# A change to a kernel

A Trainium2 kernel in raw Bass. Each change is traced through the code before it is run; then its result is given, and at the end why.

## The inputs

From the reference program:

~~~python
kernel_name = 'mk_audio_tower_d1_tok_audfeat256_r4_620835'
~~~

The reference program's inputs, by name, type and shape:

~~~text
x: float32 [128, 64, 750]
L0_tok_w: float32 [1, 64]
L0_tok_b: float32 [1]
L0_attn_Q: float32 [8, 32, 64]
L0_attn_K: float32 [8, 32, 64]
L0_attn_VO: float32 [8, 64, 64]
L0_ffn_hl_w: float32 [4, 16, 64]
L0_ffn_hl_b: float32 [4, 16]
L0_ffn_wq: float32 [4, 4, 16, 16]
L0_ffn_wk: float32 [4, 16, 16]
L0_ffn_wv: float32 [4, 16, 16]
L0_ffn_gate_w: float32 [4, 4, 64]
L0_ffn_gate_b: float32 [4, 4]
L0_ffn_ln_g: float32 [16]
L0_ffn_ln_b: float32 [16]
L0_ffn_fc1_w: float32 [16, 16]
L0_ffn_fc1_b: float32 [16]
L0_ffn_fc2_w: float32 [16, 16]
L0_ffn_fc2_b: float32 [16]
L0_ffn_fnorm_g: float32 [16]
L0_ffn_fnorm_b: float32 [16]
L0_ffn_fgate_w: float32 [4, 64]
~~~

## The kernel

This version passes the check below. Parts that the changes do not touch are left out, as marked.

~~~python
from contextlib import ExitStack
import concourse.bass as bass
from concourse import mybir
F32 = mybir.dt.float32
BF16 = mybir.dt.bfloat16
ALU = mybir.AluOpType
ACT = mybir.ActivationFunctionType
AX = mybir.AxisListType
NBATCH, NFEAT, NTIME = 128, 64, 750
KW = 8
NTOK = -(-NTIME // KW)
TP = 96
HEADS, RANK = 8, 32
NH, NE, HD = 4, 4, 16
QB = 32
WIDTH = [QB, 2 * QB, NTOK]
# ... lines 17 to 21 left out
def positive(v):
    return not isinstance(v, int) or v > 0
def exists(m, total):
    return not isinstance(m, int) or 0 <= m < total
def bcast(ap, axis, n):
    ap = ap.unsqueeze(axis)
    shape = list(ap.shape)
    shape[axis] = n
    return ap.broadcast_to(shape)
def audio_tower(nc, x, tok_w, tok_b, attn_q, attn_k, attn_vo, hl_w, hl_b, wq, wk, wv, gate_w, gate_b,
                ln_g, ln_b, fc1_w, fc1_b, fc2_w, fc2_b, fnorm_g, fnorm_b, fgate_w, out):
    with ExitStack() as ctx:
        def sb(name, shape, dt=F32):
            return ctx.enter_context(nc.sbuf_tensor(name, shape, dt))
        def sem(name):
            return ctx.enter_context(nc.semaphore(name))
        psum = ctx.enter_context(nc.psum_tensor("psum", [128, 8, 512], F32))
        ident_w = sb("ident_w", [128, 130])
        ident = ident_w[:, 0:128]
        neg_half = sb("neg_half", [TP, 16])
# ... lines 42 to 48 stand in the diff
        zeroed2 = sem("zeroed2")
        zeroed3 = sem("zeroed3")
        zeroed4 = sem("zeroed4")
        pool_own = sem("pool_own")
        consts_ready = sem("consts_ready")
        tok_loaded = sem("tok_loaded")
# ... lines 55 to 69 stand in the diff
        tok_maxed = sem("tok_maxed")
        tok_shifted = sem("tok_shifted")
# ... lines 72 to 79 left out
        h_pooled = sem("h_pooled")
        x_pairs = x.rearrange("(p two) f t -> p (two f) t", two=2)
# ... lines 82 to 104 stand in the diff
        ln_rstd = sem("ln_rstd")
        ln_done = sem("ln_done")
        at_turned = sem("at_turned")
        at_xT = sem("at_xT")
        at_projected = sem("at_projected")
        at_q = sem("at_q")
        at_scored = sem("at_scored")
        at_maxed = sem("at_maxed")
        at_shifted = sem("at_shifted")
        at_exped = sem("at_exped")
        at_summed = sem("at_summed")
        at_inverted = sem("at_inverted")
        at_normed = sem("at_normed")
        at_pturned = sem("at_pturned")
        at_pT = sem("at_pT")
        at_mixed = sem("at_mixed")
        at_cT = sem("at_cT")
        at_out = sem("at_out")
        at_added = sem("at_added")
# ... lines 124 to 139 stand in the diff
        wvT = sb("wvT", [HD, NH, HD])
        m_s = sb("m_s", [HD, NH, NE, HD])
        aq = sb("aq", [NFEAT + 1, NE, NH, 32])
        wsx = sb("wsx", [NFEAT + 1, NH, 32])
        wtok = sb("wtok", [NFEAT + 1, 2, NH, HD])
        gT = sb("gT", [128, 2, NH * NE])
# ... lines 146 to 149 left out
        b1 = sb("b1", [NFEAT, 1])
# ... lines 151 to 161 left out
        q3 = sb("q3", [128, 2, 4, NJ, NE, QB])
        va = sb("va", [TP, 2, 4, NH, 32])
        nz = sb("nz", [TP, 2, 4, NH, HD])
        resid = sb("resid", [TP, NH, HD])
# ... lines 166 to 175 stand in the diff
        gs = sb("gs", [TP, 2, 16])
        gr = sb("gr", [TP, 2, 16])
        yy = sb("yy", [TP, 2, 256])
        st = sb("st", [TP, 2, 2, 4, 16])
# ... lines 180 to 186 stand in the diff
        fo = sb("fo", [TP, 2, 256])
# ... lines 188 to 190 left out
        fm = sb("fm", [TP, 2, 4])
        fs = sb("fs", [TP, 2, 4])
        fr = sb("fr", [TP, 2, 4])
        ho = sb("ho", [TP, 2, 256])
        names3 = """ff_loaded w_made w_read ln3_stat ln3_agg ln3_var ln3_rstd ln3_done f_turned f_xT f_sx f_diag
            f_tok f_va f_q f_qc f_resid s_scored s_maxed s_shifted s_exped p_turned p_copied p_mixed c_copied c_turned c_inv c_normed
            c_guarded r0_turned r0_copied r0_gated g_added g_maxed g_shifted g_exped g_summed g_inv g_gs g_mul g_sum
            y_made y_sum y_cent y_sq y_var y_eps y_rstd y_mul y_gam fx_made r1_fxt r1_fxc r1_fc1 r1_hx h_masked r1_fc2 t_made z_made
            z_sum z_cent z_sq z_var z_eps z_rstd z_mul z_gam fo_made r1_fot r1_foc r1_fl fl_maxed fl_shifted fl_exped
            fl_summed fl_inv fl_w fo_mul ho_made causal_set"""
        S = {n: sem(n) for n in names3.split()}
# ... lines 202 to 208 left out
        F_ = psum[:, 0, :]
        def front_bank(g, e):
            return psum[:, (e + 1) % 4 if isinstance(g, int) and g == 0 else 0, 0:4 * TP]
        SJ = [psum[:, 2, NH * WIDTH[1]:NH * (WIDTH[1] + WIDTH[0])].rearrange("p (n u) -> p n u", n=NH),
              psum[:, 2, 0:NH * WIDTH[1]].rearrange("p (n u) -> p n u", n=NH),
              psum[:, 1, 0:NH * WIDTH[2]].rearrange("p (n u) -> p n u", n=NH)]
        CT = psum[:, 5, 0:NE * TP]
# ... lines 216 to 222 left out
        def _(sp):
# ... lines 224 to 267 left out
            for g2 in range(2):
                sp.wait_ge(out_done[g2], 16 * NQUAD // 2)
        @block.gpsimd
        def _(pool):
            pool.memset(ident_w[:, :], 0.0).then_inc(zeroed, 1)
            pool.memset(neg_half[:, :], -0.5).then_inc(zeroed, 1)
            pool.memset(xs[:, :, NTIME:NTOK * KW], 0.0).then_inc(zeroed, 1)
# ... lines 275 to 278 left out
            pool.affine_select(out=ident, in_=ident, compare_op=ALU.not_equal, fill=1.0,
# ... lines 280 to 286 stand in the diff
                pool.wait_ge(x_weighted_a, p + 1)
                pool.tensor_tensor(w[:, 0:4, :], w[:, 0:4, :], w[:, 4:8, :], ALU.add).then_inc(x_fold, 1)
            def tokens(q):
                for v in range(V1):
                    fold(q, v)
            tokens(0)
            with pool.Fori(1, NPAIR // V1) as q:
                tokens(q)
            def ln_power(g):
                pool.wait_ge(ln_var, g + 1)
# ... lines 297 to 315 stand in the diff
            cA = causA[:, :].rearrange("p (e t) -> p e t", e=NE)
            pool.affine_select(out=cA, in_=cA, compare_op=ALU.not_equal, fill=1.0, base=0,
                               pattern=[[0, NE], [-1, QB]], channel_multiplier=1).then_inc(causal_set, 1)
# ... lines 319 to 327 stand in the diff
            def guard(m, v, g):
                pool.wait_ge(c_normed, m + 1)
                pool.wait_ge(f_va, g + 1)
                o = o3[:, v // 4, v % 4, :, :, :]
                pool.tensor_tensor(o, o, bcast(nz[:, v // 4, v % 4, :, :], 2, NE), ALU.mult).then_inc(c_guarded, 1)
            def gates(g, g2):
                pool.wait_ge(g_inv, g + 1)
                e = ge[:, g2, :].rearrange("p (a e) -> p a e", e=NE)
                pool.tensor_tensor(e, e, bcast(gr[:, g2, :], 2, NE), ALU.mult).then_inc(g_gs, 1)
                pool.wait_ge(g_gs, g + 1)
                o = o3[:, g2, :, :, :, :].rearrange("p b n e d -> p (b n e) d")
                pool.tensor_tensor(o, o, bcast(ge[:, g2, :], 2, HD), ALU.mult).then_inc(g_mul, 1)
            def norm_square(g, g2, k, cent, sq):
                pool.wait_ge(cent, g + 1)
                pool.tensor_tensor(ysq[:, g2, k, :], yc[:, g2, k, :], yc[:, g2, k, :], ALU.mult).then_inc(sq, 1)
# ... lines 343 to 367 left out
            def experts(q):
                for v in range(V2):
# ... lines 370 to 396 left out
                    if v % 4 == 3 and exists(g + 2, NQUAD):
# ... lines 398 to 407 stand in the diff
            experts(3)
            with pool.Fori(4, NBATCH // V2 - 1) as q:
# ... lines 410 to 413 left out
        def _(pe):
            def turn(q, v):
# ... lines 416 to 420 left out
                for k in range(KW):
                    mm = pe.matmul(turned(v % 2)[:, k, 0:130], xs[:, v, k:NTOK * KW:KW], ident_w[:, :],
                                   start=True, stop=True)
                mm.then_inc(x_turned, 1)
# ... lines 425 to 430 left out
            with pe.Fori(1, NPAIR // V1) as q:
                tokens(q)
# ... lines 433 to 442 stand in the diff
                for e in range(NE):
                    c = HD * (NE * n + e)
                    mm = pe.matmul(psum[0:HD, 1, c:c + HD], wq_s[:, n, e, :], wk_s[:, n, :], start=True, stop=True)
            mm.then_inc(w_made, 1)
            pe.wait_ge(w_read, 1)
            for n in range(NH):
                pe.matmul(psum[0:NFEAT + 1, 1, 64 * n:64 * n + 64], whl[:, n, :], m_s[:, n, :, :].rearrange("p e d -> p (e d)"),
                          start=True, stop=True)
                pe.matmul(psum[0:NFEAT + 1, 2, HD * n:HD * n + HD], whl[:, n, :], wvT[:, n, :], start=True, stop=True)
                mm = pe.matmul(psum[0:NFEAT + 1, 2, 64 + HD * n:64 + HD * n + HD], whl[:, n, :], ident[0:HD, 0:HD],
                               start=True, stop=True)
# ... lines 454 to 538 stand in the diff
                    pe.wait_ge(f_qc, 4 * g)
                pe.wait_ge(ln3_done, g + 1)
                pe.transpose(F_[:, 0:TP], xn3[:, 0:2, :].rearrange("p b f -> p (b f)"), ident[0:TP, 0:TP])
                for b in range(1, 4):
                    mm = pe.transpose(F_[0:NFEAT, TP * b:TP * b + TP], xn3[:, b, :], ident[0:TP, 0:TP])
                mm.then_inc(f_turned, 1)
# ... lines 545 to 640 left out
            def experts(q):
                for v in range(V2):
# ... lines 643 to 692 left out
                    if v % 4 == 1 and more:
                        front_tok(g + 1, f2)
                    rest(19)
                    if v % 4 == 2 and more:
                        front_q(g + 1, f2, 1)
                    if v % 4 == 3 and more:
# ... lines 699 to 714 stand in the diff
            experts(3)
            with pe.Fori(4, NBATCH // V2 - 1) as q:
# ... lines 717 to 720 left out
        def _(act):
# ... lines 722 to 736 left out
            def store_h(q, v):
# ... lines 738 to 740 left out
                for b in range(2):
                    ins = act.activation(h[0:NTOK, bass.ds(2 * V1 * q + (2 * v + b), 1), :].rearrange("p o f -> p (o f)"),
                                         x_sum[0:NTOK, v, NFEAT * b:NFEAT * (b + 1)], ACT.Copy,
                                         scale=tok_r[0:NTOK, v, b:b + 1])
                ins.then_inc(h_pooled, 1)
            def tokens(q):
                for v in range(V1):
                    exp_tok(q, v)
                    weigh(q, v)
                    if exists(V1 * q + v - 2, NPAIR):
                        store_h(q if v > 1 else q - 1, (v - 2) % V1)
            tokens(0)
# ... lines 753 to 759 stand in the diff
            act.wait_ge(w_made, 2)
            act.activation(aq[:, :, :, 0:HD].rearrange("p e n d -> p n e d"),
                           psum[0:NFEAT + 1, 1, 0:256].rearrange("p (n e d) -> p n e d", n=NH, e=NE), ACT.Copy).then_inc(w_read, 1)
            act.activation(wtok[:, :, :, :].rearrange("p a n d -> p (a n d)"), psum[0:NFEAT + 1, 2, 0:128], ACT.Copy).then_inc(w_read, 1)
# ... lines 764 to 820 stand in the diff
            def front_diag(g, g2):
                act.wait_ge(f_sx, g + 1)
                for n in range(NH):
                    rows = slice(32 * n, 32 * n + 32)
                    ins = act.activation(sxd[rows, g2, :, n, :], F_[rows, 0:4 * TP].rearrange("p (b t) -> p b t", b=4)[:, :, 0:NTOK],
                                         ACT.Copy)
                ins.then_inc(f_diag, 1)
            def front_q(g, g2, e):
                act.wait_ge(f_q, 4 * g + e + 1)
                act.activation(q3[:, g2, :, :, e, :], front_bank(g, e).rearrange("p (b j t) -> p b j t", b=4, j=NJ),
                               ACT.Copy).then_inc(f_qc, 1)
# ... lines 832 to 846 left out
            def experts(q):
                for v in range(V2):
# ... lines 849 to 887 left out
                    if v % 4 == 1 and exists(G13, NQUAD):
                        g2 = (v - 13) // 4 % 2
                        act.wait_ge(r1_fc1, G13 + 1)
                        act.activation(hx[:, g2, :], R1[0:NFEAT, 0:4 * TP], ACT.Relu, bias=b1[:, :]).then_inc(r1_hx, 1)
# ... lines 892 to 897 left out
                    if v % 4 == 2 and more:
                        front_q(g + 1, f2, 1)
                    if v % 4 == 3 and more:
                        front_q(g + 1, f2, 3)
# ... lines 902 to 910 stand in the diff
            experts(0)
# ... lines 912 to 914 left out
            with act.Fori(4, NBATCH // V2 - 1) as q:
# ... lines 916 to 919 left out
        def _(dve):
            def shift_tok(q, v):
# ... lines 922 to 924 left out
                dve.tensor_scalar(s, turned(v2)[:, :, 128:130], tokb[0:NTOK, :], None, ALU.add).then_inc(tok_scored, 1)
# ... lines 926 to 930 left out
            def weigh(q, v):
# ... lines 932 to 938 left out
                dve.tensor_tensor(xw[0:NTOK, v2, 0:KD, :].rearrange("p k (b f) -> p k b f", b=2),
                                  turned(v2)[:, 0:KD, 0:128].rearrange("p k (b f) -> p k b f", b=2),
                                  bcast(e.rearrange("p (k b) -> p k b", b=2)[:, 0:KD, :], 3, NFEAT), ALU.mult).then_inc(x_weighted, 1)
# ... lines 942 to 944 left out
                dve.reciprocal(tok_r[0:NTOK, v, :], tok_l[0:NTOK, v2, :]).then_inc(tok_inverted, 1)
            def sum_tok(q, v):
                p, v2 = V1 * q + v, v % 2
                dve.wait_ge(x_fold, p + 1)
                dve.tensor_reduce(x_sum[0:NTOK, v, :], xw[0:NTOK, v2, 0:4, :].rearrange("p k c -> p c k"), AX.X,
                                  ALU.add).then_inc(x_summed, 1)
            def tokens(q):
                for v in range(V1):
                    shift_tok(q, v)
# ... lines 954 to 962 stand in the diff
            dve.memset(aq[:, :, :, :], 0.0).then_inc(zeroed3, 1)
# ... lines 964 to 966 left out
            dve.memset(va[:, :, :, :, HD:32], 1.0).then_inc(zeroed4, 1)
# ... lines 968 to 970 left out
            tokens(0)
# ... lines 972 to 978 stand in the diff
                        ins = dve.bn_stats(ln_bn[:, b, :], h[:, bass.ds(4 * g + b, 1), :].rearrange("p o f -> p (o f)"))
# ... lines 980 to 1045 stand in the diff
                    ins = dve.bn_stats(l3_bn[:, b, :], h[:, bass.ds(4 * g + b, 1), :].rearrange("p o f -> p (o f)"))
                ins.then_inc(ln3_stat, 1)
                dve.wait_ge(ln3_stat, g + 1)
                dve.memset(spot[:, :], 0.0)
                for b in range(4):
                    ins = dve.bn_aggr(l3_mv[:, b, :], l3_bn[:, b, :])
                ins.then_inc(ln3_agg, 1)
                dve.wait_ge(ln3_agg, g + 1)
                dve.tensor_scalar(l3_ve[:, 0:4], l3_mv[:, 0:4, 1], EPS_LN, None, ALU.add).then_inc(ln3_var, 1)
# ... lines 1055 to 1156 left out
            def experts(q):
                for v in range(V2):
# ... lines 1159 to 1201 left out
                    if v % 4 == 3 and exists(g + 2, NQUAD):
# ... lines 1203 to 1215 stand in the diff
            experts(2)
            experts(3)
            with dve.Fori(4, NBATCH // V2 - 1) as q:
# ... lines 1219 to 1239 left out
~~~

## The check

Each version is built for the chip and then run in the instruction-level simulator with its race detector on. The run must end, and the outputs must be finite and agree with the reference within bounds. A version can fail by a data race, a semaphore race, a deadlock, NaN or inf, wrong values, a read of memory that it has not written, or a refusal by the build. The simulator fills memory that was never written with NaN and refuses most reads of bytes that still belong to an earlier tile. The race detector takes semaphore waits and drains, with what follows from them, as order. Queue order serves between TensorE's matmuls and transposes, except in the row-tile case below; on another engine it does not order a compute instruction's write after an earlier compute instruction's read, whatever the distance. It also counts as data races, when nothing orders them, two engines on one PSUM bank and 32-partition quadrant, reads included; two matmuls from different row tiles of one tiling mode into one bank and quadrant; and two Pool instructions in which different Q7 cores both read or both write the same 16 partitions, the cores being counted from each operand's start partition. A wait on an engine's compute instruction covers its earlier compute instructions. Most reads of SBUF or PSUM bytes last written under another tensor's name are refused, padding included.

## Change 1, to the kernel above

~~~diff
--- before.py
+++ after.py
@@ -42,7 +42,7 @@
         tokb = sb("tokb", [TP, 1])
         q_w = sb("q_w", [RANK, HEADS, NFEAT])
         k_w = sb("k_w", [RANK, HEADS, NFEAT])
-        g_w = sb("g_w", [128, HEADS * NFEAT])
+        g_w = sb("g_w", [128, 2, 128])
         vo_w = sb("vo_w", [128, HEADS // 2, NFEAT])
         h = sb("h", [TP, NBATCH, NFEAT])
         zeroed = sem("zeroed")
@@ -55,15 +55,12 @@
         attn_loaded = sem("attn_loaded")
         NPAIR = NBATCH // 2
         V1 = 4
-        xs = sb("xs", [128, V1, NTOK * KW])
         tok_s = sb("tok_s", [TP, 2, 2 * KW])
         tok_m = sb("tok_m", [TP, 2, 2])
         tok_d = sb("tok_d", [TP, 2, 2 * KW])
         tok_e = sb("tok_e", [TP, 2, 2 * KW])
         tok_l = sb("tok_l", [TP, 2, 2])
         tok_r = sb("tok_r", [TP, V1, 2])
-        xw = sb("xw", [TP, 2, KW, 128])
-        x_sum = sb("x_sum", [TP, V1, 128])
         x_loaded = [sem(f"x_loaded{i}") for i in range(V1)]
         x_turned = sem("x_turned")
         tok_scored = sem("tok_scored")
@@ -82,23 +79,27 @@
         def turned(v2):
             return psum[0:NTOK, 4 * v2:4 * v2 + 4, :].rearrange("p a (two c) -> p (a two) c", two=2)
         V2 = 8
+        V4 = 4
         NQUAD = NBATCH // 4
         HP = HEADS // 2
         NT = 3
+        TB = 32
         ln_bn = sb("ln_bn", [TP, 4, 6])
         ln_mv = sb("ln_mv", [TP, 4, 2])
         ln_ve = sb("ln_ve", [TP, 4])
         ln_rs = sb("ln_rs", [TP, 4])
         spot = sb("spot", [1, 1])
-        xn = sb("xn", [TP, 2, 4, 2, NFEAT])
-        xT = sb("xT", [128, 2, 4, 2, NTOK])
-        qs = sb("qs", [128, 2, 4, HP, TP])
-        mx = sb("mx", [128, 2, NT, 2])
-        pl = sb("pl", [128, 2, NT, 2])
-        pr = sb("pr", [128, 4, NT, 2])
-        pu = sb("pu", [128, 4, NT, 2, NTOK])
-        pT = sb("pT", [NTOK, 2, HP * TP])
-        cT = sb("cT", [128, 2, HP, TP])
+        xc = sb("xc", [TP, 4, NFEAT])
+        xn = sb("xn", [TP, V4, 4, 2, NFEAT])
+        xT = sb("xT", [128, 2, 4, TP])
+        kp = sb("kp", [128, 2, 4, HP, TP])
+        mx = sb("mx", [128, NT, 2, HP])
+        pl = sb("pl", [128, NT, 2, HP])
+        pr = sb("pr", [128, NT, 2, HP])
+        pu = sb("pu", [128, NT, 2, HP, NTOK])
+        pT = sb("pT", [NTOK, 2, 2, HP, NT, 4, TB])
+        cT = sb("cT", [128, 4, HP, TP])
+        ln_cent = sem("ln_cent")
         ln_stat = sem("ln_stat")
         ln_agg = sem("ln_agg")
         ln_var = sem("ln_var")
@@ -124,16 +125,27 @@
         g_made = sem("g_made")
         g_ready = sem("g_ready")
         at_Q = psum[:, 0, 0:4 * TP].rearrange("p (b t) -> p b t", b=4)
-        def at_S(v):
-            s = psum[:, 1 + 2 * (v % 2):3 + 2 * (v % 2), :].rearrange("p a (two c) -> p (a two) c", two=2)
-            return s[:, 0:NT, 0:2 * NTOK]
-        def at_proj(g, hp):
-            bank = hp if isinstance(g, int) and g == 0 else 0
-            return psum[:, bank, 0:4 * TP].rearrange("p (b t) -> p b t", b=4)[:, :, 0:NTOK]
-        at_P = psum[0:NTOK, 5, 0:NT * 128]
-        at_C = psum[:, 6, 0:HP * TP]
-        at_O = psum[0:TP, 7, 0:NFEAT]
+        def at_proj(half):
+            return psum[:, 7 * half, 0:4 * TP].rearrange("p (b t) -> p b t", b=4)
+        def at_bank(slot, par):
+            return psum[:, 1 + 2 * slot + par, 0:HP * NTOK]
+        def at_S(slot):
+            return psum[:, 1 + 2 * slot:3 + 2 * slot, 0:HP * NTOK].rearrange("p a (h u) -> p a h u", h=HP)
+        def at_P(ring):
+            return psum[0:NTOK, 5 + ring, :]
+        def at_C(ring):
+            return psum[:, 5 + ring, 0:HP * TP]
+        def at_O(half):
+            return psum[0:TP, 6, 0:2 * NFEAT]
+        with ExitStack() as early:
+            xs = early.enter_context(nc.sbuf_tensor("xs", [128, V1, NTOK * KW], F32))
+            xw = early.enter_context(nc.sbuf_tensor("xw", [TP, 2, KW, 128], F32))
+            x_sum = early.enter_context(nc.sbuf_tensor("x_sum", [TP, V1, 128], F32))
         NJ = 3
+        pT3 = sb("pT3", [NTOK, NH, NE, NJ, QB])
+        o3 = sb("o3", [TP, 2, 4, NH, NE, HD])
+        oT = sb("oT", [128, 2, 4, TP])
+        fxT = sb("fxT", [NFEAT, 2, 4 * TP])
         whl = sb("whl", [HD, NH, NFEAT + 1])
         wq_s = sb("wq_s", [HD, NH, NE, HD])
         wk_s = sb("wk_s", [HD, NH, HD])
@@ -166,10 +178,7 @@
         mx3 = sb("mx3", [128, 2, NJ, NH])
         pu3 = sb("pu3", [128, 2, NH, NJ, NTOK])
         ct3 = sb("ct3", [128, NE, TP])
-        pT3 = sb("pT3", [NTOK, NH, NE, NJ, QB])
         r3 = sb("r3", [TP, 2, NH * NE])
-        o3 = sb("o3", [TP, 2, 4, NH, NE, HD])
-        oT = sb("oT", [128, 2, 4, TP])
         gl = sb("gl", [TP, 2, 64])
         ge = sb("ge", [TP, 2, 64])
         gm = sb("gm", [TP, 2, 16])
@@ -180,7 +189,6 @@
         yc = sb("yc", [TP, 2, 2, 256])
         ysq = sb("ysq", [TP, 2, 2, 256])
         fx = sb("fx", [TP, 2, 256])
-        fxT = sb("fxT", [NFEAT, 2, 4 * TP])
         hx = sb("hx", [NFEAT, 2, 4 * TP])
         hxm = sb("hxm", [NFEAT + 1, 2, 4 * TP])
         ft = sb("ft", [TP, 2, 256])
@@ -280,7 +288,7 @@
                                base=0, pattern=[[-1, 128]], channel_multiplier=1).then_inc(pool_own, 1)
             pool.wait_ge(pool_own, 1)
             pool.memset(h[64:TP, :, :], 0.0).then_inc(zeroed2, 1)
-            pool.wait_ge(zeroed2, 4)
+            pool.wait_ge(zeroed2, 1)
             def fold(q, v):
                 p, w = V1 * q + v, xw[0:NTOK, v % 2, :, :]
                 pool.wait_ge(x_weighted, p + 1)
@@ -297,19 +305,36 @@
                 if positive(g):
                     pool.wait_ge(ln_done, g)
                 pool.tensor_tensor(ln_rs[:, 0:4], ln_ve[:, 0:4], neg_half[:, 0:4], ALU.pow).then_inc(ln_rstd, 1)
-            def norm_p(m, v):
-                pool.wait_ge(at_inverted, m + 1)
-                p = pu[:, v % 4, :, :, :].rearrange("p a b u -> p (a b) u")
-                pool.tensor_tensor(p, p, bcast(pr[:, v % 4, :, :].rearrange("p a b -> p (a b)"), 2, NTOK),
+            def ln_apply(g, r):
+                pool.wait_ge(ln_agg, g + 1)
+                pool.tensor_tensor(xc[:, :, :], h[:, bass.ds(4 * g, 4), :], bcast(ln_mv[:, :, 0], 2, NFEAT),
+                                   ALU.subtract).then_inc(ln_cent, 1)
+                pool.wait_ge(ln_cent, g + 1)
+                pool.wait_ge(ln_rstd, g + 1)
+                if positive(4 * (g - V4)):
+                    pool.wait_ge(at_mixed, 4 * (g - V4) + 4)
+                elif not isinstance(g, int) or g == V4:
+                    pool.wait_ge(at_mixed, 4)
+                for a in range(2):
+                    ins = pool.tensor_tensor(xn[:, r, :, a, :], xc[:, :, :], bcast(ln_rs[:, :], 2, NFEAT), ALU.mult)
+                ins.then_inc(ln_done, 1)
+            def norm_p(s, j):
+                pool.wait_ge(at_inverted, s + 1)
+                p = pu[:, j, :, :, :].rearrange("p a b u -> p (a b) u")
+                pool.tensor_tensor(p, p, bcast(pr[:, j, :, :].rearrange("p a b -> p (a b)"), 2, NTOK),
                                    ALU.mult).then_inc(at_normed, 1)
-            def attention(q):
-                for v in range(V2):
-                    m, g = V2 * q + v, 2 * q + v // 4
-                    if exists(m - 1, NBATCH):
-                        norm_p(m - 1, (v - 1) % V2)
-                    if v % 4 == 0 and exists(g + 1, NQUAD):
-                        ln_power(g + 1)
-            ln_power(0)
+            def attention(g, r):
+                for j in range(NT):
+                    s = NT * g + j
+                    if exists(s - 1, NT * NQUAD):
+                        norm_p(s - 1, (j - 1) % NT)
+                    if j == 1 and exists(g + 2, NQUAD):
+                        ln_power(g + 2)
+                    if j == 2 and exists(g + 2, NQUAD):
+                        ln_apply(g + 2, (r + 2) % V4)
+            for g in range(2):
+                ln_power(g)
+                ln_apply(g, g)
             pool.memset(causA[:, :], 0.0).then_inc(causal_set, 1)
             pool.memset(causB[:, :, :], 0.0).then_inc(causal_set, 1)
             pool.wait_ge(causal_set, 2)
@@ -319,9 +344,11 @@
             pool.affine_select(out=causB[:, :, :], in_=causB[:, :, :], compare_op=ALU.is_ge, fill=MASKED, base=0,
                                pattern=[[0, NH], [-1, QB]], channel_multiplier=1).then_inc(causal_set, 1)
             pool.wait_ge(causal_set, 4)
-            attention(0)
-            with pool.Fori(1, NBATCH // V2 - 1) as q:
-                attention(q)
+            for r in range(V4):
+                attention(r, r)
+            with pool.Fori(1, NQUAD // V4 - 1) as q:
+                for r in range(V4):
+                    attention(V4 * q + r, r)
             def power3(g):
                 pool.wait_ge(ln3_var, g + 1)
                 pool.tensor_tensor(l3_rs[:, 0:4], l3_ve[:, 0:4], neg_half[:, 0:4], ALU.pow).then_inc(ln3_rstd, 1)
@@ -398,10 +425,13 @@
                         power3(g + 2)
                     for s in (12, 18, 21, 8, 11, 17):
                         rest(s)
+            for r in range(V4 - 1):
+                attention(NQUAD - V4 + r, r)
             power3(0)
             power3(1)
-            attention(NBATCH // V2 - 1)
-            attention(NBATCH // V2)
+            attention(NQUAD - 1, V4 - 1)
+            attention(NQUAD, 0)
+            attention(NQUAD + 1, 1)
             experts(0)
             experts(1)
             experts(2)
@@ -433,10 +463,13 @@
             pe.wait_ge(x_weighted, NPAIR - 1)
             pe.wait_ge(x_weighted_a, NPAIR - 1)
             pe.wait_ge(attn_loaded, 16 * 4)
-            pe.wait_ge(zeroed2, 4)
-            for hd in range(HEADS):
-                mm = pe.matmul(psum[0:NFEAT, 0, NFEAT * hd:NFEAT * (hd + 1)], q_w[:, hd, :], k_w[:, hd, :],
-                               start=True, stop=True)
+            pe.wait_ge(zeroed2, 1)
+            for half in range(2):
+                for i in range(2):
+                    for par in range(2):
+                        hd = 2 * (2 * i + half) + par
+                        mm = pe.matmul(psum[64 * half:64 * half + 64, 0, 64 * (2 * i + par):64 * (2 * i + par) + 64],
+                                       k_w[:, hd, :], q_w[:, hd, :], start=True, stop=True)
             mm.then_inc(g_made, 1)
             pe.wait_ge(ff_loaded, FF_LOADS)
             for n in range(NH):
@@ -454,85 +487,119 @@
             mm.then_inc(w_made, 1)
             pe.wait_ge(w_read, 4)
             pe.wait_ge(g_ready, 1)
-            def turn_x(g, g2):
+            def turn_x(g, r):
                 pe.wait_ge(ln_done, g + 1)
                 if positive(4 * g):
                     pe.wait_ge(at_q, 4 * g)
                 for b in range(4):
-                    mm = pe.transpose(at_Q[:, b, :], xn[:, g2, b, :, :].rearrange("p a f -> p (a f)"), ident[0:TP, 0:TP])
+                    mm = pe.transpose(at_Q[:, b, :], xn[:, r, b, :, :].rearrange("p a f -> p (a f)"), ident[0:TP, 0:TP])
                 mm.then_inc(at_turned, 1)
-            def project(g, g2, hp):
-                if hp == 0:
+            def project(g, r, i):
+                if i == 0:
                     pe.wait_ge(at_xT, g + 1)
-                elif positive(g):
-                    pe.wait_ge(at_q, 4 * g + hp)
-                pe.matmul(at_proj(g, hp), g_w[:, 128 * hp:128 * (hp + 1)], xT[:, g2, :, 0, :],
-                          start=True, stop=True).then_inc(at_projected, 1)
-            def score(m, g, v):
-                b, g2 = v % 4, v // 4
+                else:
+                    pe.wait_ge(at_q, 4 * g + 2)
+                for half in range(2):
+                    rows = slice(64 * half, 64 * half + 64)
+                    mm = pe.matmul(at_proj(half), g_w[rows, i, :], xT[rows, r % 2, :, :], start=True, stop=True)
+                mm.then_inc(at_projected, 1)
+            def score(g, r, j):
+                s = NT * g + j
+                if j == 0:
+                    pe.wait_ge(at_q, 4 * g + 4)
+                if positive(s - 1):
+                    pe.wait_ge(at_shifted, s - 1)
+                pe.wait_ge(g_ready, 1)
+                for b in range(4):
+                    for par in range(2):
+                        rows = slice(64 * par, 64 * par + 64)
+                        mm = pe.matmul(at_bank((r + j) % 2, par)[TB * b:TB * b + TB, :],
+                                       xT[rows, r % 2, b, TB * j:TB * j + TB], kp[rows, r % 2, b, :, 0:NTOK],
+                                       start=True, stop=True)
+                mm.then_inc(at_scored, 1)
+            def turn_p(s, j, par, ring):
+                pe.wait_ge(at_normed, s + 1)
+                if positive(2 * s + par - 1):
+                    pe.wait_ge(at_pT, 2 * s + par - 1)
+                for hp in range(HP):
+                    mm = pe.transpose(at_P(ring)[:, 128 * hp:128 * hp + 128], pu[:, j, par, hp, :], ident)
+                mm.then_inc(at_pturned, 1)
+            def mix(g, r, b, ring):
                 if b == 0:
-                    pe.wait_ge(at_q, 4 * g + 4)
-                if positive(m - 1):
-                    pe.wait_ge(at_shifted, m - 1)
-                q = qs[:, g2, b, :, :].rearrange("p a t -> p (a t)")
-                for t in range(NT):
-                    mm = pe.matmul(at_S(v)[:, t, :], q[:, 128 * t:128 * (t + 1)],
-                                   xT[:, g2, b, :, :].rearrange("p a u -> p (a u)"), start=True, stop=True)
-                mm.then_inc(at_scored, 1)
-            def turn_p(m, v, par):
-                pe.wait_ge(at_normed, m + 1)
-                if positive(2 * m + par):
-                    pe.wait_ge(at_pT, 2 * m + par)
-                for t in range(NT):
-                    mm = pe.transpose(at_P[:, 128 * t:128 * (t + 1)], pu[:, v % 4, t, par, :], ident)
-                mm.then_inc(at_pturned, 1)
-            def mix(m, v, par):
-                pe.wait_ge(at_pT, 2 * m + par + 1)
-                if par == 0 and positive(m):
-                    pe.wait_ge(at_cT, m)
-                pe.matmul(at_C[64 * par:64 * par + 64, :], xn[0:NTOK, v // 4, v % 4, 0, :], pT[:, par, :],
-                          start=True, stop=True).then_inc(at_mixed, 1)
-            def give_out(m, v):
-                pe.wait_ge(at_cT, m + 1)
-                if positive(m):
-                    pe.wait_ge(at_added, m)
-                for hp in range(HP):
-                    mm = pe.matmul(at_O, cT[:, v % 2, hp, :], vo_w[:, hp, :], start=(hp == 0), stop=(hp == HP - 1))
+                    pe.wait_ge(at_pT, 2 * NT * g + 2 * NT)
+                elif b == 1 and exists(g + 1, NQUAD):
+                    pe.wait_ge(at_pT, 2 * NT * g + 2 * NT + 1)
+                elif b == 2:
+                    pe.wait_ge(at_cT, 4 * g + 2)
+                elif b == 3:
+                    pe.wait_ge(at_cT, 4 * g + 1)
+                    if exists(g + 1, NQUAD):
+                        pe.wait_ge(at_pT, 2 * NT * g + 2 * NT + 2)
+                for par in range(2):
+                    mm = pe.matmul(at_C(ring)[64 * par:64 * par + 64, :], xn[0:NTOK, r, b, 0, :],
+                                   pT[:, r % 2, par, :, :, b, :], start=True, stop=True)
+                mm.then_inc(at_mixed, 1)
+            def give_out(g, half):
+                pe.wait_ge(at_cT, 4 * g + 4)
+                if half == 1:
+                    pe.wait_ge(at_added, 2 * g + 1)
+                for b in (2 * half, 2 * half + 1):
+                    for hp in range(HP):
+                        mm = pe.matmul(at_O(half)[:, NFEAT * (b % 2):NFEAT * (b % 2) + NFEAT], cT[:, b, hp, :], vo_w[:, hp, :],
+                                       start=(hp == 0), stop=(hp == HP - 1))
                 mm.then_inc(at_out, 1)
-            def attention(q):
-                for v in range(V2):
-                    m, g, g2 = V2 * q + v, 2 * q + v // 4, (v // 4 + 1) % 2
-                    more = exists(g + 1, NQUAD)
-                    v2, v3 = (v - 2) % V2, (v - 3) % V2
-                    if exists(m - 2, NBATCH):
-                        turn_p(m - 2, v2, 0)
-                    if v % 4 == 3 and more:
-                        project(g + 1, g2, 1)
-                    if exists(m, NBATCH):
-                        score(m, g, v)
-                    if exists(m - 2, NBATCH):
-                        turn_p(m - 2, v2, 1)
-                    if v % 4 == 2 and more:
-                        turn_x(g + 1, g2)
-                    if v % 4 == 3 and more:
-                        project(g + 1, g2, 2)
-                    if exists(m - 3, NBATCH):
-                        give_out(m - 3, v3)
-                    if v % 4 == 2 and more:
-                        project(g + 1, g2, 0)
-                    if v % 4 == 3 and more:
-                        project(g + 1, g2, 3)
-                    if exists(m - 2, NBATCH):
-                        mix(m - 2, v2, 0)
-                        mix(m - 2, v2, 1)
+            def attention(g, r):
+                more, now, before, past = (exists(g + d, NQUAD) for d in (1, 0, -1, -2))
+                s, r1, b1 = NT * g, (r + 1) % V4, (r - 1) % V4
+                if now:
+                    score(g, r, 0)
+                if more:
+                    turn_x(g + 1, r1)
+                if before:
+                    turn_p(s - 2, 1, 0, 0)
+                if past:
+                    give_out(g - 2, 0)
+                if before:
+                    if past:
+                        pe.wait_ge(at_cT, 4 * (g - 2) + 4)
+                    turn_p(s - 2, 1, 1, 0)
+                if more:
+                    project(g + 1, r1, 0)
+                if now:
+                    score(g, r, 1)
+                if past:
+                    give_out(g - 2, 1)
+                if before:
+                    turn_p(s - 1, 2, 0, 0)
+                if more:
+                    project(g + 1, r1, 1)
+                if before:
+                    if past:
+                        pe.wait_ge(at_added, 2 * (g - 2) + 2)
+                    turn_p(s - 1, 2, 1, 1)
+                if now:
+                    score(g, r, 2)
+                    turn_p(s, 0, 0, 0)
+                if before:
+                    mix(g - 1, b1, 0, 1)
+                    mix(g - 1, b1, 1, 0)
+                if now:
+                    if before:
+                        pe.wait_ge(at_cT, 4 * (g - 1) + 1)
+                    turn_p(s, 0, 1, 1)
+                if before:
+                    mix(g - 1, b1, 2, 0)
+                    mix(g - 1, b1, 3, 1)
             turn_x(0, 0)
-            for hp in range(HP):
-                project(0, 0, hp)
+            for i in range(2):
+                project(0, 0, i)
             pe.wait_ge(x_weighted, NPAIR)
             pe.wait_ge(x_weighted_a, NPAIR)
-            attention(0)
-            with pe.Fori(1, NBATCH // V2 - 1) as q:
-                attention(q)
+            for r in range(V4):
+                attention(r, r)
+            with pe.Fori(1, NQUAD // V4 - 1) as q:
+                for r in range(V4):
+                    attention(V4 * q + r, r)
             pe.wait_ge(causal_set, 4)
             def front_turn(g, g2):
                 if positive(g):
@@ -699,16 +766,18 @@
                         front_q(g + 1, f2, 3)
                     if exists(m - 1, NBATCH):
                         mix3(m - 1, (v - 1) % V2)
-            attention(NBATCH // V2 - 1)
+            for r in range(V4):
+                attention(NQUAD - V4 + r, r)
             pe.wait_ge(at_q, HP * NQUAD)
             front_turn(0, 0)
-            attention(NBATCH // V2)
+            attention(NQUAD, 0)
             front_sx(0, 0)
+            attention(NQUAD + 1, 1)
             front_tok(0, 0)
-            pe.wait_ge(at_shifted, NBATCH)
+            pe.wait_ge(at_shifted, NT * NQUAD)
             for e in range(NE):
                 front_q(0, 0, e)
-            pe.wait_ge(at_added, NBATCH)
+            pe.wait_ge(at_added, 2 * NQUAD)
             experts(0)
             experts(1)
             experts(2)
@@ -753,7 +822,8 @@
             with act.Fori(1, NPAIR // V1) as q:
                 tokens(q)
             act.wait_ge(g_made, 1)
-            act.activation(g_w[0:NFEAT, :], psum[0:NFEAT, 0, :], ACT.Copy, scale=float(NFEAT) ** -0.5).then_inc(g_ready, 1)
+            act.activation(g_w[:, :, :].rearrange("p i c -> p (i c)"), psum[:, 0, 0:256], ACT.Copy,
+                           scale=float(NFEAT) ** -0.5).then_inc(g_ready, 1)
             act.wait_ge(w_made, 1)
             act.activation(m_s[:, :, :, :].rearrange("p n e d -> p (n e d)"), psum[0:HD, 1, 0:256], ACT.Copy,
                            scale=float(HD) ** 0.5).then_inc(w_read, 1)
@@ -764,57 +834,69 @@
             act.activation(wsx[:, :, 0:HD], psum[0:NFEAT + 1, 2, 64:128].rearrange("p (n d) -> p n d", n=NH), ACT.Copy).then_inc(w_read, 1)
             store_h(NPAIR // V1 - 1, V1 - 2)
             store_h(NPAIR // V1 - 1, V1 - 1)
-            def copy_xT(g, g2):
+            def copy_xT(g, r):
                 act.wait_ge(at_turned, g + 1)
-                for par in range(2):
-                    rows = slice(64 * par, 64 * par + 64)
-                    ins = act.activation(xT[rows, g2, :, par, :], at_Q[rows, :, 0:NTOK], ACT.Copy)
-                ins.then_inc(at_xT, 1)
-            def copy_q(g, g2, hp):
-                act.wait_ge(at_projected, 4 * g + hp + 1)
-                act.activation(qs[:, g2, :, hp, 0:NTOK], at_proj(g, hp), ACT.Copy).then_inc(at_q, 1)
-            def exp_s(m, v):
-                act.wait_ge(at_shifted, m + 1)
-                p = pu[:, v % 4, :, :, :].rearrange("p a b u -> p (a b u)")
+                act.activation(xT[:, r % 2, :, :].rearrange("p b t -> p (b t)"),
+                               at_Q.rearrange("p b t -> p (b t)"), ACT.Copy).then_inc(at_xT, 1)
+            def copy_k(g, r, i):
+                act.wait_ge(at_projected, 2 * g + i + 1)
+                for half in range(2):
+                    act.activation(kp[:, r % 2, :, 2 * i + half, :], at_proj(half), ACT.Copy).then_inc(at_q, 1)
+            def exp_s(s, j):
+                act.wait_ge(at_shifted, s + 1)
+                p = pu[:, j, :, :, :].rearrange("p a b u -> p (a b u)")
                 act.activation(p, p, ACT.Exp).then_inc(at_exped, 1)
-            def copy_pT(m, par):
-                act.wait_ge(at_pturned, 2 * m + par + 1)
-                if positive(2 * m + par - 1):
-                    act.wait_ge(at_mixed, 2 * m + par - 1)
-                act.activation(pT[:, par, :], at_P, ACT.Copy).then_inc(at_pT, 1)
-            def copy_cT(m, v):
-                act.wait_ge(at_mixed, 2 * m + 2)
-                if positive(m - 1):
-                    act.wait_ge(at_out, m - 1)
-                act.activation(cT[:, v % 2, :, :].rearrange("p a t -> p (a t)"), at_C, ACT.Copy).then_inc(at_cT, 1)
-            def attention(q):
-                for v in range(V2):
-                    m, g, g2 = V2 * q + v, 2 * q + v // 4, (v // 4 + 1) % 2
-                    more = exists(g + 1, NQUAD)
-                    if exists(m - 2, NBATCH):
-                        copy_pT(m - 2, 0)
-                    if exists(m - 3, NBATCH):
-                        copy_cT(m - 3, (v - 3) % V2)
-                    if v % 4 == 3 and more:
-                        copy_q(g + 1, g2, 1)
-                    if exists(m - 2, NBATCH):
-                        copy_pT(m - 2, 1)
-                    if v % 4 == 2 and more:
-                        copy_xT(g + 1, g2)
-                    if v % 4 == 3 and more:
-                        copy_q(g + 1, g2, 2)
-                    if v % 4 == 3 and more:
-                        copy_q(g + 1, g2, 3)
-                    if v % 4 == 2 and more:
-                        copy_q(g + 1, g2, 0)
-                    if exists(m, NBATCH):
-                        exp_s(m, v)
+            def copy_pT(g, r, j, par, ring):
+                s = NT * g + j
+                act.wait_ge(at_pturned, 2 * s + par + 1)
+                if j == 0 and par == 0 and exists(g - 2, NQUAD):
+                    act.wait_ge(at_mixed, 4 * (g - 2) + 4)
+                act.activation(pT[:, r % 2, par, :, j, :, :].rearrange("p h b t -> p h (b t)"),
+                               at_P(ring).rearrange("p (h c) -> p h c", h=HP), ACT.Copy).then_inc(at_pT, 1)
+            def copy_cT(g, b, ring):
+                act.wait_ge(at_mixed, 4 * g + b + 1)
+                if b == 0 and positive(2 * g):
+                    act.wait_ge(at_out, 2 * g)
+                act.activation(cT[:, b, :, :].rearrange("p a t -> p (a t)"), at_C(ring), ACT.Copy).then_inc(at_cT, 1)
+            def attention(g, r):
+                more, now, before = (exists(g + d, NQUAD) for d in (1, 0, -1))
+                s, r1, b1 = NT * g, (r + 1) % V4, (r - 1) % V4
+                if before:
+                    exp_s(s - 1, 2)
+                if more:
+                    copy_xT(g + 1, r1)
+                if before:
+                    copy_pT(g - 1, b1, 1, 0, 0)
+                    copy_pT(g - 1, b1, 1, 1, 0)
+                if more:
+                    copy_k(g + 1, r1, 0)
+                if now:
+                    exp_s(s, 0)
+                if before:
+                    copy_pT(g - 1, b1, 2, 0, 0)
+                if more:
+                    copy_k(g + 1, r1, 1)
+                if before:
+                    copy_pT(g - 1, b1, 2, 1, 1)
+                if now:
+                    exp_s(s + 1, 1)
+                    copy_pT(g, r, 0, 0, 0)
+                if before:
+                    copy_cT(g - 1, 0, 1)
+                    copy_cT(g - 1, 1, 0)
+                if now:
+                    copy_pT(g, r, 0, 1, 1)
+                if before:
+                    copy_cT(g - 1, 2, 0)
+                    copy_cT(g - 1, 3, 1)
             copy_xT(0, 0)
-            for hp in range(HP):
-                copy_q(0, 0, hp)
-            attention(0)
-            with act.Fori(1, NBATCH // V2 - 1) as q:
-                attention(q)
+            for i in range(2):
+                copy_k(0, 0, i)
+            for r in range(V4):
+                attention(r, r)
+            with act.Fori(1, NQUAD // V4 - 1) as q:
+                for r in range(V4):
+                    attention(V4 * q + r, r)
             def front_xT(g):
                 act.wait_ge(f_turned, g + 1)
                 act.activation(x3T[0:NFEAT, :, :].rearrange("p b t -> p (b t)"), F_[0:NFEAT, 0:4 * TP], ACT.Copy).then_inc(f_xT, 1)
@@ -902,9 +984,11 @@
                     rest(19)
                     rest(7)
                     rest(20)
-            attention(NBATCH // V2 - 1)
+            for r in range(V4):
+                attention(NQUAD - V4 + r, r)
             front_xT(0)
-            attention(NBATCH // V2)
+            attention(NQUAD, 0)
+            attention(NQUAD + 1, 1)
             front_diag(0, 0)
             for e in range(NE):
                 front_q(0, 0, e)
@@ -954,9 +1038,6 @@
                     if exists(V1 * q + v - 2, NPAIR):
                         sum_tok(q if v > 1 else q - 1, (v - 2) % V1)
                     weigh(q, v)
-            dve.memset(xT[:, :, :, :, :], 0.0).then_inc(zeroed2, 1)
-            dve.memset(qs[:, :, :, :, NTOK:TP], 0.0).then_inc(zeroed2, 1)
-            dve.memset(g_w[64:128, :], 0.0).then_inc(zeroed2, 1)
             dve.memset(gT[:, :, :], 0.0).then_inc(zeroed3, 1)
             dve.memset(fc1[:, :], 0.0).then_inc(zeroed3, 1)
             dve.memset(fc2[:, :], 0.0).then_inc(zeroed3, 1)
@@ -972,7 +1053,7 @@
             with dve.Fori(1, NPAIR // V1) as q:
                 tokens(q)
             dve.wait_ge(h_pooled, 2)
-            dve.wait_ge(zeroed2, 4)
+            dve.wait_ge(zeroed2, 1)
             def ln_stats(g, part):
                 if part == 0:
                     for b in range(4):
@@ -980,66 +1061,56 @@
                     ins.then_inc(ln_stat, 1)
                 else:
                     dve.wait_ge(ln_stat, g + 1)
+                    if positive(g):
+                        dve.wait_ge(ln_done, g)
                     dve.memset(spot[:, :], 0.0)
                     for b in range(4):
                         ins = dve.bn_aggr(ln_mv[:, b, :], ln_bn[:, b, :])
                     ins.then_inc(ln_agg, 1)
                     dve.wait_ge(ln_agg, g + 1)
                     dve.tensor_scalar(ln_ve[:, 0:4], ln_mv[:, 0:4, 1], EPS_LN, None, ALU.add).then_inc(ln_var, 1)
-            def ln_apply(g, g2):
-                dve.wait_ge(ln_rstd, g + 1)
-                if positive(8 * (g - 1)):
-                    dve.wait_ge(at_mixed, 8 * (g - 1))
-                for b in range(4):
-                    ins = dve.tensor_scalar(xn[:, g2, b, :, :], h[:, bass.ds(4 * g + b, 1), :].broadcast_to([TP, 2, NFEAT]),
-                                            ln_mv[:, b, 0:1], ln_rs[:, b:b + 1], ALU.subtract, ALU.mult)
-                ins.then_inc(ln_done, 1)
-            def shift(m, v):
-                s = at_S(v).rearrange("p a (b u) -> p a b u", b=2)
-                dve.wait_ge(at_scored, m + 1)
-                dve.tensor_reduce(mx[:, v % 2, :, :], s, AX.X, ALU.max).then_inc(at_maxed, 1)
-                dve.wait_ge(at_maxed, m + 1)
-                if positive(2 * (m - 4) + 2):
-                    dve.wait_ge(at_pturned, 2 * (m - 4) + 2)
-                dve.tensor_tensor(pu[:, v % 4, :, :, :], s, bcast(mx[:, v % 2, :, :], 3, NTOK), ALU.subtract)\
-                   .then_inc(at_shifted, 1)
-            def sums(m, v):
-                dve.wait_ge(at_exped, m + 1)
-                dve.tensor_reduce(pl[:, v % 2, :, :], pu[:, v % 4, :, :, :], AX.X, ALU.add).then_inc(at_summed, 1)
-                dve.wait_ge(at_summed, m + 1)
-                if positive(m - 3):
-                    dve.wait_ge(at_normed, m - 3)
-                dve.reciprocal(pr[:, v % 4, :, :], pl[:, v % 2, :, :]).then_inc(at_inverted, 1)
-            def add_out(m):
-                dve.wait_ge(at_out, m + 1)
-                hm = h[:, bass.ds(m, 1), :].rearrange("p o f -> p (o f)")
-                dve.tensor_tensor(hm, at_O, hm, ALU.add).then_inc(at_added, 1)
-            def attention(q):
-                for v in range(V2):
-                    m, g, g2 = V2 * q + v, 2 * q + v // 4, (v // 4 + 1) % 2
-                    more = exists(g + 1, NQUAD)
-                    if v % 4 == 2 and more:
-                        ln_apply(g + 1, g2)
-                    if exists(m - 1, NBATCH):
-                        sums(m - 1, (v - 1) % V2)
-                    if exists(m, NBATCH):
-                        shift(m, v)
-                    if v % 4 == 3 and exists(g + 2, NQUAD):
-                        ln_stats(g + 2, 0)
-                    if v % 4 == 0 and more:
-                        ln_stats(g + 1, 1)
-                    if exists(m - 3, NBATCH):
-                        add_out(m - 3)
+            def shift(s, r, j):
+                sc = at_S((r + j) % 2)
+                dve.wait_ge(at_scored, s + 1)
+                dve.tensor_reduce(mx[:, j, :, :], sc, AX.X, ALU.max).then_inc(at_maxed, 1)
+                dve.wait_ge(at_maxed, s + 1)
+                if positive(2 * (s - NT) + 2):
+                    dve.wait_ge(at_pturned, 2 * (s - NT) + 2)
+                dve.tensor_tensor(pu[:, j, :, :, :], sc, bcast(mx[:, j, :, :], 3, NTOK), ALU.subtract).then_inc(at_shifted, 1)
+            def sums(s, j):
+                dve.wait_ge(at_exped, s + 1)
+                dve.tensor_reduce(pl[:, j, :, :], pu[:, j, :, :, :], AX.X, ALU.add).then_inc(at_summed, 1)
+                dve.wait_ge(at_summed, s + 1)
+                if positive(s - NT + 1):
+                    dve.wait_ge(at_normed, s - NT + 1)
+                dve.reciprocal(pr[:, j, :, :], pl[:, j, :, :]).then_inc(at_inverted, 1)
+            def add_out(g, half):
+                dve.wait_ge(at_out, 2 * g + half + 1)
+                hm = h[:, bass.ds(4 * g + 2 * half, 2), :]
+                dve.tensor_tensor(hm, at_O(half).rearrange("p (b f) -> p b f", b=2), hm, ALU.add).then_inc(at_added, 1)
+            def attention(g, r):
+                for j in range(NT):
+                    s = NT * g + j
+                    if exists(s, NT * NQUAD):
+                        shift(s, r, j)
+                    if exists(s - 1, NT * NQUAD):
+                        sums(s - 1, (j - 1) % NT)
+                    if j < 2 and exists(g - 2, NQUAD):
+                        add_out(g - 2, j)
+                    if j < 2 and exists(g + 2, NQUAD):
+                        ln_stats(g + 2, j)
             ln_stats(0, 0)
             ln_stats(0, 1)
             sum_tok(NPAIR // V1 - 1, V1 - 2)
             sum_tok(NPAIR // V1 - 1, V1 - 1)
-            ln_apply(0, 0)
             dve.wait_ge(h_pooled, NPAIR)
             ln_stats(1, 0)
-            attention(0)
-            with dve.Fori(1, NBATCH // V2 - 1) as q:
-                attention(q)
+            ln_stats(1, 1)
+            for r in range(V4):
+                attention(r, r)
+            with dve.Fori(1, NQUAD // V4 - 1) as q:
+                for r in range(V4):
+                    attention(V4 * q + r, r)
             dve.wait_ge(ff_loaded, FF_LOADS)
             def stats3(g):
                 for b in range(4):
@@ -1203,13 +1274,16 @@
                         stats3(g + 2)
                     for s in (8, 21, 20, 14, 13, 7, 18, 12, 16, 15, 10, 9):
                         rest(s)
-            dve.wait_ge(at_added, 8)
+            for r in range(V4 - 1):
+                attention(NQUAD - V4 + r, r)
+            dve.wait_ge(at_added, 4)
             stats3(0)
             apply3(0)
             stats3(1)
-            attention(NBATCH // V2 - 1)
-            attention(NBATCH // V2)
-            dve.wait_ge(at_added, NBATCH)
+            attention(NQUAD - 1, V4 - 1)
+            attention(NQUAD, 0)
+            attention(NQUAD + 1, 1)
+            dve.wait_ge(at_added, 2 * NQUAD)
             front_va(0, 0)
             experts(0)
             experts(1)
~~~

### Trace

1. The hunks in diff order.
- `g_w` becomes [128, 2, 128].
- `xs`, `xw` and `x_sum` move into a nested `with ExitStack() as early`.
- `xc`, `kp` and `ln_cent` are new. `xn`, `xT`, `mx`, `pl`, `pr`, `pu`, `pT` and `cT` are reshaped.
- PSUM views: `at_proj` uses banks 0 and 7, `at_bank`/`at_S` banks 1 to 4, `at_P` and `at_C` banks 5 and 6 by `ring`, and `at_O` bank 6.
- `pT3`, `o3`, `oT` and `fxT` are allocated right after `early` closes, ahead of `whl`.
- Pool: `zeroed2` falls to 1, `ln_apply` moves here, `norm_p` is per (quad, j).
- PE: new Gram matmuls, `project`, `score`, `turn_p`, `mix`, `give_out` and schedule.
- ACT: `copy_k`, `copy_pT` and `copy_cT` get new counts and rings.
- DVE: three memsets go, `shift`, `sums` and `add_out` are re-indexed, tail waits are rescaled.

2. `zeroed2` had four increments: one Pool memset of `h` and three DVE memsets (`xT`, `qs`, `g_w[64:128]`). The three are removed and all waits become 1. Are the formerly zeroed bytes still written? `g_w` is now copied whole from `psum[:, 0, 0:256]`. The Gram matmuls write partitions 0-63 and 64-127 over columns 64*(2*i+par), that is 0 to 255. `xT` is copied over all 128 partitions and all TP columns. `kp` is copied over all TP columns from `at_proj(half)`, which K=64, N=384 matmuls write. Nothing unwritten is read here.

3. Gram math: `hd = 2*(2*i+half)+par`, K = 32, output [64, 64]. `project` takes `rows` of half 0 into bank 0 and of half 1 into bank 7. Two row tiles, two banks, so the row-tile rule holds. `score` sends par 0 and par 1 to separate banks `1+2*slot+par`, with width 4*94 = 376 columns, which fits a bank. Shapes hold.

4. Where do the tensors under `early` lie? Per partition, `xs` is 4*752*4 = 12032 B, `xw` 8192 B and `x_sum` 2048 B, 22272 B in all. After the block closes, `pT3` takes 6144, `o3` 8192, `oT` 3072 and `fxT` 3072, which is 20480 B. With base B, `whl` (1040 B) then begins at B+20480 if the freed space is reused from its start, while `x_sum` covers B+20224 to B+22272. Is `whl` loaded only after `x_sum` is finished? PE does `pe.wait_ge(ff_loaded, FF_LOADS)` and reads `whl` before `w_made` reaches its last value. ACT runs `store_h(NPAIR // V1 - 1, V1 - 2)`, which reads `x_sum` slot 2 (B+21248 to B+21760), only after `act.wait_ge(w_made, 2)`. DVE writes that slot in `sum_tok(NPAIR // V1 - 1, V1 - 2)` with no wait on `ff_loaded` or `w_made`. So the PE reads of `whl` are unordered against DVE's write on partitions 0 to 15, under that placement. Had the hidden load waited for the sum, ACT would read bytes that `whl` holds. The DMA lines are left out and the allocator's placement is not printed, so this stays a strong suspicion, not the only basis.

5. The PSUM rings of `turn_p`. The wait is `if positive(2 * s + par - 1): pe.wait_ge(at_pT, 2 * s + par - 1)`. Number the transposes k = 2*s+par. A wait for k-1 proves that copies 0 to k-2 are done; copy k-1 is not covered. That suits strictly alternating rings. Do they alternate?

6. In PE's `attention(g, r)`, with `s = 3g`, the calls are `turn_p(s - 2, 1, 0, 0)`, `turn_p(s - 2, 1, 1, 0)`, `turn_p(s - 1, 2, 0, 0)`, `turn_p(s - 1, 2, 1, 1)`, `turn_p(s, 0, 0, 0)`, `turn_p(s, 0, 1, 1)`. The first three all have ring 0, which is bank 5. ACT matches: `copy_pT(g - 1, b1, 1, 0, 0)` and `copy_pT(g - 1, b1, 1, 1, 0)` both read `at_P(0)`.

7. Run g = 0. `before` is false, so only k = 0 (ring 0) and k = 1 (ring 1) are issued. ACT copies both, bringing `at_pT` to 2.

8. Run g = 1, s = 3. `score(1, 1, 0)` waits `at_q` 8 and `at_shifted` 2. `turn_x(2, 2)` waits `ln_done` 3 and `at_q` 8. `turn_p(1, 1, 0, 0)` is k = 2: it waits `at_normed` 2 and `at_pT` 1, then writes four transposes to bank 5. `past` is false (g-2 = -1), so neither `give_out` nor the `at_cT` wait appears. Next is `turn_p(1, 1, 1, 0)`, k = 3: it waits `at_normed` 2, already met, and `at_pT` 2, which copies 0 and 1 meet. It writes bank 5 at once.

9. Does something else hold PE back until ACT's copy of k = 2? That copy is what raises `at_pT` to 3, after `act.wait_ge(at_pturned, 3)`. PE asks only for 2, and no instruction stands between the two `turn_p` calls at g = 1. So ACT reads partitions 0-93 of bank 5 while PE writes the same columns, with no order. The Trainium skill's PSUM page says that a TensorE write and a ScalarE read in one bank and quadrant at the same time raise a collision, and that bank use needs a semaphore guard. The copy may also pick up par 1's data.

10. The middle trips, g = 5 say: between the two calls stand `give_out(3, 0)` with `at_cT` 16 and the explicit wait `at_cT` 16. Both concern copies that ACT made at the end of `attention(4)`, before `copy_pT` of k = 2*13 = 26. They do not cover it. The pair is open on every trip, the tail included.

11. k = 4 at g = 1: `turn_p(2, 2, 0, 0)` waits `at_pT` 3, leaving copy 3 of bank 5 uncovered. `project(2, 2, 0)` waits `at_xT` 3, which ACT raises before copy k = 2, and `score(1, 1, 1)` waits `at_shifted` 3. Neither orders copy 3, so this is a second opening of the same kind.

12. Briefly, the rest. `at_O` in bank 6 follows `at_cT` 4g+4 and is released by `at_added` before `turn_p(s - 1, 2, 1, 1)`. `mix` reads `pT[:, r % 2, par, :, :, b, :]`, 4*3*32 = 384 columns, matching `at_C`. Pool's `ln_apply` guards `xn` by `at_mixed` 4(g-V4)+4. These close.

13. Weighing: the ring-0 pair in steps 6 to 9 needs no unseen line. PE's rewrite of bank 5 and ACT's read of it have no wait between them from g = 1 on. The overlap of step 4, if placed as computed, would most likely show as a race too, and earlier. The forecast is a data race, with a refused read of foreign bytes as the lesser alternative.

Verdict before the run: it fails with a data race (chance of passing: 5 in 100).

### Result

The version failed with a data race.

~~~text
RaceCondition: Single-core race (core 0)
WRITE(whl) without proper synchronization with prior op READ(x_sum) which is Activation instruction #129, but this WRITE is only synchronized with Activation instructions through #120. The current op is SDMA packets on HWDGE queue of SP (qSPDynamicHW) engines 0,1,2,3,4,5,6,7,8,9,10,11,12,13,14,15 (#52 on engine 0).
Prior Instruction I-5644 : ACT Activation out=[dt.float32@h_set:R[Activation_tmp_5642][[8192, 94], [1, 64]]] in=[dt.float32@x_sum_set+64:[[512, 94], [1, 64]], 0, dt.float32@tok_r_set+1:[[8, 94], [1, 1]], 0] func=ActivationFunctionType.Copy  update:S[h_pooled]++1
Current Instruction I-125 :  SP DMACopy out=[dt.float32@whl_set:[[260, 16], [65, 4], [1, 64]]] in=[dt.float32@in_L0_ffn_hl_w_set:[[64, 16], [1024, 4], [1, 64]]] queue=qSPDynamicHW mode=Copy oob_is_err=True cce_op=AluOpType.bypass single_packet=False ant_dge_precooked=True  update:S[ff_loaded]+=16
~~~

## Trying a fix

Step 4: placed at B+20480, `whl` meets slot 0's second half, `x_sum_set+64`; SP's load I-125 is ordered through ACT #120, not read #129. Late-used `hx` must fill the gap. Bank 5 also needs full `at_pT` waits (steps 9, 11) and an earlier `at_cT` wait.

~~~diff
--- before.py
+++ after.py
@@ -147,4 +147,5 @@
         oT = sb("oT", [128, 2, 4, TP])
         fxT = sb("fxT", [NFEAT, 2, 4 * TP])
+        hx = sb("hx", [NFEAT, 2, 4 * TP])
         whl = sb("whl", [HD, NH, NFEAT + 1])
         wq_s = sb("wq_s", [HD, NH, NE, HD])
@@ -190,5 +191,4 @@
         ysq = sb("ysq", [TP, 2, 2, 256])
         fx = sb("fx", [TP, 2, 256])
-        hx = sb("hx", [NFEAT, 2, 4 * TP])
         hxm = sb("hxm", [NFEAT + 1, 2, 4 * TP])
         ft = sb("ft", [TP, 2, 256])
@@ -520,6 +520,6 @@
             def turn_p(s, j, par, ring):
                 pe.wait_ge(at_normed, s + 1)
-                if positive(2 * s + par - 1):
-                    pe.wait_ge(at_pT, 2 * s + par - 1)
+                if positive(2 * s + par):
+                    pe.wait_ge(at_pT, 2 * s + par)
                 for hp in range(HP):
                     mm = pe.transpose(at_P(ring)[:, 128 * hp:128 * hp + 128], pu[:, j, par, hp, :], ident)
@@ -557,10 +557,10 @@
                     turn_x(g + 1, r1)
                 if before:
+                    if past:
+                        pe.wait_ge(at_cT, 4 * (g - 2) + 4)
                     turn_p(s - 2, 1, 0, 0)
                 if past:
                     give_out(g - 2, 0)
                 if before:
-                    if past:
-                        pe.wait_ge(at_cT, 4 * (g - 2) + 4)
                     turn_p(s - 2, 1, 1, 0)
                 if more:
~~~

With `hx`, 23552 bytes of late-written tensors cover the 22272 of `early`, so no load lands there; the total is unchanged. Each `turn_p` now follows every earlier `copy_pT`, and the moved wait covers `copy_cT(g - 2, 2, 0)` before bank 5 is rewritten. ACT's order reaches each awaited copy without a later PE step, so no deadlock is expected. Left-out lines, such as the banks of `front_tok`, remain the main risk. Chance of passing: 72 in 100.

The patched version passed the check.

The run shows that the change passes the check with `hx` in the gap and the bank 5 hunks together; the patched version was not run on a chip. "must fill the gap" is too strong: `yy`, 2048 B, is also large enough for the missing 1792 B, and would serve if its writers, which are left out, come as late. That nothing early writes `hx` rests on left-out lines too, and on the run. "full `at_pT` waits" holds for (j, par) = (1, 1) and (2, 0); elsewhere they are not needed, and at (2, 1) and (0, 0) they give up overlap between rings. For the moved wait, `at_cT` 4 * (g - 2) + 3 would do. No run tested the bank 5 hunks or the move of `hx` alone.

## Why change 1 failed

The rule, from the check's report, is that a DMA write must be ordered after earlier reads of the same bytes, whatever tensor names they go under. Before the change `x_sum` had bytes of its own, so the load of `whl` needed no order against the token phase. A chip could be harmed too: the DMA is not held behind that read, so `store_h` could scale weight bytes into `h`.

The trace in hindsight. The forecast was right, but step 13 rested it on the bank 5 rewrite, while the message names `whl` against `x_sum`. Step 4 had that overlap with right byte counts, but followed slot 2 and DVE's write; the reported access is ACT's read of slot 0, b = 1. Its guessed placement is borne out by the message.

Steps 5 to 11 hold on the code, though no run reported them: k = 3 waits `at_pT` 2 and needs 3. The patched version waits for it.

The trace missed another bank 5 opening, also reported by no run: the first `turn_p` of a trip may overwrite `at_C(0)` before `copy_cT(g - 2, 2, 0)`. The patched version closes it with the moved `at_cT` wait.

To carry over. When a change frees early buffers for reuse, lay out in bytes the tensors allocated afterwards until the freed bytes are covered. A write to one of them on those bytes, by a DMA or by an engine, must be ordered after the old tensor's last reads and writes there; otherwise the tensor needs a place outside the freed bytes.
